# A change to a kernel

A Trainium2 kernel in raw Bass. Each change is traced through the code before it is run; then its result is given, and at the end why.

## The inputs

From the reference program:

~~~python
kernel_name = 'mk_adaln_d1_jaxref_r8_09df8c'
~~~

The reference program's inputs, by name, type and shape:

~~~text
L0_attn_x: float32 [32, 256, 128]
L0_attn_wq: float32 [128, 128]
L0_attn_wk: float32 [128, 128]
L0_attn_wv: float32 [128, 128]
L0_attn_wgq: float32 [128, 64]
L0_attn_wgk: float32 [128, 64]
L0_attn_wgv: float32 [128, 64]
L0_attn_r_out_w: float32 [64, 128]
L0_attn_gate_local_w: float32 [16, 8]
L0_attn_gate_remote_w: float32 [16, 8]
L0_attn_w_out: float32 [128, 128]
L0_ffn_gate_w1: float32 [128, 128]
L0_ffn_gate_b1: float32 [128]
L0_ffn_gate_w2: float32 [8, 128]
L0_ffn_gate_b2: float32 [8]
L0_ffn_W1: float32 [512, 128]
L0_ffn_b1: float32 [512]
L0_ffn_W2: float32 [128, 512]
L0_ffn_b2: float32 [128]
L0_ffn_TW1: float32 [8, 512, 128]
L0_ffn_Tb1: float32 [8, 512]
L0_ffn_TW2: float32 [8, 128, 512]
L0_ffn_Tb2: float32 [8, 128]
L0_c: float32 [32, 128]
L0_wmod: float32 [128, 768]
~~~

## The kernel

This version passes the check below. Parts that the changes do not touch are left out, as marked.

~~~python
from contextlib import ExitStack
import numpy as np
import concourse.bass as bass
from concourse import mybir
F32 = mybir.dt.float32
ALU = mybir.AluOpType
ACT = mybir.ActivationFunctionType
AX = mybir.AxisListType
P = 128
D = 128
H, HD = 16, 8
LH = 8
W = 32
NL = 64
E = 8
HALF = 2 * W
BIG = 1e30
def adaln_block(nc, ins, out):
    x_d = ins["L0_attn_x"]
    B, S, _ = x_d.shape
    F = ins["L0_ffn_W1"].shape[0]
    T = S // P
    NB = S // W
    BT = P // W
    POOL = S // NL
    G = H // 4
    LG = LH // 4
    J = P // E
    GB = 8
    NG = B // GB
    FC = F // P
    KW = S + W
    SCALE = float(HD) ** -0.5
    N_KBD = 16 * G
    N_VBD = 16 * 4
    with ExitStack() as ctx:
        def sb(name, shape, dt=F32):
            return ctx.enter_context(nc.sbuf_tensor(name, shape, dt))
        def sem(name):
            return ctx.enter_context(nc.semaphore(name))
        SB = [ctx.enter_context(nc.psum_tensor(f"SB{k}", [P, 512], F32)) for k in range(4)]
        WB = [ctx.enter_context(nc.psum_tensor(f"WB{k}", [P, 512], F32)) for k in range(4)]
        wq, wk = sb("wq", [P, D]), sb("wk", [P, D])
        wv = sb("wv", [P, D])
# ... lines 45 to 50 left out
        tri, tri4, w_out, wqT, wv_in, gate_cols = (early[:, k, :] for k in range(6))
        c_rows, silu_a, silu_b, silu_c, ga_sign, ga_abs = (early[0:B, k, :] for k in range(6, 12))
        gb_sign, gb_abs = early[:, 12, 0:B], early[:, 12, B:2 * B]
        PT = sb("PT", [P, G * 2 * S + 2 * P])
        wmod = PT[:, 0:6 * D]
        W1 = PT[:, 6 * D:6 * D + F].rearrange("p (c h) -> p c h", c=F // P)
        W2 = PT[:, 6 * D + F:6 * D + 2 * F]
        gate_w1, gate_w2, ga_row = (PT[0:n, 6 * D + 2 * F + k * P:6 * D + 2 * F + (k + 1) * P]
                                    for k, n in enumerate((P, E, B)))
        gate_col = sb("gate_col", [P, 2])
        gate_w1T, gate_w2T = sb("gate_w1T", [P, D]), sb("gate_w2T", [P, E])
        gate_b1, gate_b2 = sb("gate_b1", [P, 1]), sb("gate_b2", [E, 1])
        b1_col, b2_col = sb("b1_col", [P, FC]), sb("b2_col", [P, 1])
        tb1, tb2 = sb("tb1", [E, F]), sb("tb2", [E, D])
        W1T, W2T = sb("W1T", [P, F]), sb("W2T", [P, FC, D])
        TW1 = sb("TW1", [P, F // J, D])
        TW2 = sb("TW2", [P, D // J, F])
        ident = sb("ident", [P, P])
        quad = sb("quad", [P, 4])
# ... lines 70 to 72 left out
        jmask = sb("jmask", [P, J])
        gate_w = sb("gate_w", [P, 2, D])
        cur = sb("cur", [P, W])
        win = sb("win", [P, HALF])
# ... lines 77 to 79 left out
        saT, ca1T, sbT, cb1T, gbT = (sb(n, [P, B]) for n in ("saT", "ca1T", "sbT", "cb1T", "gbT"))
        GA = sb("GA", [P, B * D])
        x_all = sb("x_all", [P, B * S])
        h2T = sb("h2T", [P, B * S])
        hsum = sb("hsum", [P, B])
# ... lines 85 to 90 left out
        QT = [sb(f"QT{k}", [P, S]) for k in range(2)]
        K_ch = sb("K_ch", [P, S])
        KM = sb("KM", [P, 4, S])
        bd_scale = sb("bd_scale", [P, 4])
        KBD = sb("KBD", [P, H, KW])
        mask_rows = sb("mask_rows", [P, KW])
        GQT, GKT = sb("GQT", [P, S]), sb("GKT", [NL, NL])
        GKBD = sb("GKBD", [P, LH, NL])
        V_rows = sb("V_rows", [P, T, D])
        VBD = sb("VBD", [P, NB, 4, HD * G])
        GVBD = sb("GVBD", [P, 2, LG, W])
        mx, lmx = sb("mx", [P, 4, 8]), sb("lmx", [P, T, LH])
        PlA, PlB = sb("PlA", [P, 1, LH * W]), sb("PlB", [P, 2, LH * W])
        PL = sb("PL", [P, LG, S + P])
# ... lines 105 to 110 left out
        gT = sb("gT", [E, B])
        e_rows = sb("e_rows", [E, E, J])
        Gd = sb("Gd", [P, NG * J * GB])
        mb1T, mb2T, gmb2T = sb("mb1T", [P, FC, B]), sb("mb2T", [P, B]), sb("gmb2T", [P, B])
        mW1 = KBD[:].rearrange("p h k -> p (h k)")[:, 0:GB * F].rearrange("p (b f) -> p b f", b=GB)
        mW2 = GA[:].rearrange("p (c b h) -> p c b h", c=FC, b=GB)
# ... lines 117 to 141 left out
        (stat_d, aggr_d, eps_d, rstd_d_s, xn_d_s, x2T_done, h2T_ready, hid_done, hid_summed) = (
            sem(n) for n in ("stat_d", "aggr_d", "eps_d", "rstd_d_s", "xn_d_s", "x2T_done", "h2T_ready",
                             "hid_done", "hid_summed"))
        (g_done, g_ready, mix_done, mixed, ffn1_done, gelu_done, ffn2_done, fT_ready, fin_done, o_ready) = (
            sem(n) for n in ("g_done", "g_ready", "mix_done", "mixed", "ffn1_done", "gelu_done", "ffn2_done",
                             "fT_ready", "fin_done", "o_ready"))
        stored = [sem(f"stored{k}") for k in range(2)]
        def bc(ap, shape, *axes):
            for a in axes:
                ap = ap.unsqueeze(a)
            return ap.to_broadcast(shape)
        def at_least(eng, s, value):
            if not isinstance(value, int) or value > 0:
                eng.wait_ge(s, value)
# ... lines 156 to 162 left out
        def pipeline(eng, step, after=None):
            for it in range(4):
                step(it)
                if after is not None:
                    after(it)
            with eng.Fori(4, B) as it:
                step(it)
            for it in range(B, B + 4):
                step(it)
        def has(it, lag):
            return not isinstance(it, int) or 0 <= it - lag < B
        PT_BANKS = SB
        ga_dram = nc.dram_tensor("ga_rows", (B, D), F32, kind="Internal").ap()
        v_dram = nc.dram_tensor("v_rows", (S, 4, HD * G), F32, kind="Internal").ap()
        block = ctx.enter_context(nc.Block())
        def column(a):
            return a.rearrange("(p a) -> p a", a=1)
# ... lines 180 to 191 left out
        ] + [(b1_col[:, c:c + 1], column(ins["L0_ffn_b1"][c * P:(c + 1) * P])) for c in range(FC)] + [
            (r_out[0:NL, 0, :], ins["L0_attn_r_out_w"]), (r_out[NL:P, 1, :], ins["L0_attn_r_out_w"]),
        ]
        N_MOD, N_ATTN, N_W, N_TW = 16 * len(mod_w), 16 * len(attn_w), 16 * len(rest_w), 16 * 2 * E
        @block.sync
        def _(sp):
            def load_x(b):
                sp.dma_start(x_all[:, bass.ds(b * S, S)].rearrange("p (t d) -> p t d", t=T),
                             x_d[bass.ds(b, 1)].rearrange("b (t p) d -> p (b t) d", p=P)).then_inc(x_loaded, 16)
            def load(weights, loaded):
                for dst, src in weights:
                    sp.dma_start(dst[:] if not isinstance(dst, bass.AP) else dst, src).then_inc(loaded, 16)
            load_x(0)
            load(mod_w, mod_loaded)
            load(attn_w, attn_loaded)
            def step(it):
                if has(it, 0):
                    sp.wait_ge(x_loaded, 16 * (it + 1))
                    if not isinstance(it, int) or it + 1 < B:
                        load_x(it + 1)
                if has(it, 1):
                    sp.wait_ge(vrows_ready, it)
                    sp.dma_start(v_dram.rearrange("(t p) h n -> p t (h n)", p=P), V_rows[:]).then_inc(v_stored, 16)
                    sp.wait_ge(km_ready, it)
                    for g in range(G):
                        sp.dma_start(KBD[W * g:W * g + W, 4 * g:4 * g + 4, W:KW], KM[W * g:W * g + W]
                                     ).then_inc(kbd_loaded, 16)
                    sp.wait_ge(v_stored, 16 * it)
                    sp.wait_ge(pv_done, it)
                    for h in range(4):
                        sp.dma_start(VBD[W * h:W * h + W, :, h, :], v_dram[:, h, :].rearrange("(k c) n -> c k n", c=W)
                                     ).then_inc(vbd_loaded, 16)
            step(0)
            sp.wait_ge(zeros_ready, 1)
            load(rest_w, w_loaded)
            sp.wait_ge(zeros_ready, 2)
            sp.wait_ge(masks_ready, 1)
            for q in range(4):
                heads = slice(8, 16) if q < 2 else slice(0, 8)
                sp.dma_start(KBD[W * q:W * q + W, heads, :], bc(mask_rows[W * q:W * q + W, :], [W, 8, KW], 1)
                             ).then_inc(masks_loaded, 16)
            step(1)
            step(2)
            with sp.Fori(3, B - 1) as it:
                step(it)
            step(B - 1)
            step(B)
            with sp.Fori(0, NG) as g:
                for j in range(GB):
                    sp.wait_ge(o_ready, g * GB + (j + 1))
                    sp.dma_start(out[bass.ds(g * GB + j, 1)].rearrange("b (t p) d -> p (b t) d", p=P),
                                 o_sb[j % 2][:].rearrange("p (t d) -> p t d", t=T)).then_inc(stored[j % 2], 16)
            for k in range(2):
                sp.wait_ge(stored[k], 16 * B // 2)
        @block.gpsimd
        def _(pool):
            nc.gpsimd.memset(ident[:], 0.0).then_inc(mask_ready, 1)
            pool.wait_ge(mask_ready, 1)
            nc.gpsimd.affine_select(out=ident[:], in_=ident[:], compare_op=ALU.not_equal, fill=1.0, base=0,
                                    pattern=[[-1, P]], channel_multiplier=1).then_inc(mask_ready, 1)
            nc.gpsimd.memset(minus_half[:], -0.5).then_inc(mask_ready, 1)
            nc.gpsimd.memset(eps_row[:], 1e-5).then_inc(mask_ready, 1)
            nc.gpsimd.memset(r_out[:], 0.0).then_inc(zeros_ready, 1)
            pool.wait_ge(mask_ready, 4)
            def inv_std(b, aggr, mv, ve, eps, rstd, rstd_s):
                pool.wait_ge(aggr, T * (b + 1))
                nc.gpsimd.tensor_tensor(ve[:], mv[:, :, 1], eps_row[:], ALU.add).then_inc(eps, 1)
                pool.wait_ge(eps, b + 1)
                nc.gpsimd.tensor_tensor(rstd[:], ve[:], minus_half[:], ALU.pow).then_inc(rstd_s, 1)
            def step(it):
                if has(it, 1):
                    b = it - 1
                    pool.wait_ge(k_ready, b + 1)
                    nc.gpsimd.tensor_tensor(KM[:], bc(K_ch[:], [P, 4, S], 1), bc(bd_scale[:], [P, 4, S], 2), ALU.mult
                                            ).then_inc(km_ready, 1)
                if has(it, 0):
                    inv_std(it, aggr_a, mv_a, ve_a, eps_a, rstd_a, rstd_a_s)
                if has(it, 4):
                    inv_std(it - 4, aggr_d, mv_d, ve_d, eps_d, rstd_d, rstd_d_s)
                if has(it, 1):
                    b = it - 1
                    pool.wait_ge(gq_ready, 2 * (b + 1))
                    nc.gpsimd.tensor_tensor(GKBD[0:NL], bc(GKT[:], [NL, LH, NL], 1),
                                            bc(head[0:NL, 0:LH], [NL, LH, NL], 2), ALU.mult).then_inc(gkbd_ready, 1)
                if has(it, 3):
                    b = it - 3
                    pool.wait_ge(yga_ready, b + 1)
                    xb = x_all[:, bass.ds(b * S, S)]
                    nc.gpsimd.tensor_tensor(xb, xb, y_ga[:], ALU.add).then_inc(x1_ready, 1)
                if has(it, 2):
                    b = it - 2
                    pool.wait_ge(ag_ready, b + 1)
                    pool.wait_ge(remg_ready, b + 1)
                    at_least(pool, y_done, b)
                    nc.gpsimd.tensor_tensor(attT[:], a_gated[:], rem_g[:], ALU.add).then_inc(att_ready, 1)
            def after(it):
                if it == 0:
                    nc.gpsimd.memset(tri[:], 1.0).then_inc(mask_ready, 1)
                    pool.wait_ge(mask_ready, 5)
                    nc.gpsimd.affine_select(out=tri[:], in_=tri[:], compare_op=ALU.is_ge, fill=0.0, base=0,
                                            pattern=[[-1, P]], channel_multiplier=1).then_inc(mask_ready, 1)
                    nc.gpsimd.memset(KBD[:], 0.0).then_inc(zeros_ready, 1)
                    nc.gpsimd.memset(VBD[:], 0.0).then_inc(pv_done, 1)
                    pool.wait_ge(head_ready, 1)
                if it == 1:
                    pool.wait_ge(ga_ready, 1)
                    pool.dma_start(ga_dram, ga_row).then_inc(ga_stored, 16)
                    pool.wait_ge(ga_stored, 16)
                    pool.dma_start(GA[:], bc(ga_dram.rearrange("b d -> (b d)"), [P, B * D], 0)).then_inc(ga_loaded, 16)
                for e in (2 * it, 2 * it + 1):
                    pool.dma_start(TW1[J * e:J * e + J], ins["L0_ffn_TW1"][e].rearrange("(i j) h -> j i h", j=J)
                                   ).then_inc(tw_loaded, 16)
                    pool.dma_start(TW2[J * e:J * e + J], ins["L0_ffn_TW2"][e].rearrange("(i j) f -> j i f", j=J)
                                   ).then_inc(tw_loaded, 16)
            pipeline(pool, step, after)
        @block.scalar
        def _(act):
# ... lines 309 to 315 left out
            def step(it):
# ... lines 317 to 353 left out
                if has(it, 4):
# ... lines 355 to 359 left out
                    nc.scalar.activation(SB[1][:, 0:S], SB[1][:, 0:S], ACT.Relu, bias=gate_b1[:],
                                         accum_out=hsum[:, bass.ds(b, 1)]).then_inc(hid_summed, 1)
                if has(it, 0):
                    act.wait_ge(xT_done, it + 1)
                    at_least(act, hp_ready, it)
                    if isinstance(it, int) and it == 0:
                        act.wait_ge(mod_ready, 1)
                    nc.scalar.activation(hT[:], SB[0][:, 0:S], ACT.Identity, scale=ca1T[:, bass.ds(it, 1)],
                                         bias=saT[:, bass.ds(it, 1)]).then_inc(hT_ready, 1)
                if has(it, 1):
                    b = it - 1
# ... lines 371 to 379 left out
            def after(it):
                if it == 0:
                    act.wait_ge(wqT_done, 1)
                    nc.scalar.copy(wqT, SB[1][:, 0:D]).then_inc(wqT_ready, 1)
                    act.wait_ge(gate_w_done, 1)
                    for k in range(2):
                        nc.scalar.copy(gate_w[:, k, :].rearrange("p (h d) -> p h d", d=HD),
                                       bc(SB[2][:, k * H:(k + 1) * H], [P, H, HD], 2)).then_inc(gate_w_ready, 1)
                if it == 1:
                    act.wait_ge(wT_done, 1)
                    nc.scalar.copy(W1T[:], WB[3][:]).then_inc(wT_ready, 1)
                    act.wait_ge(wT_done, 2)
                    nc.scalar.copy(W2T[:].rearrange("p c h -> p (c h)"), WB[3][:]).then_inc(wT_ready, 1)
                    act.wait_ge(wT_done, 3)
                    nc.scalar.copy(gate_w1T[:], WB[3][:, 0:P]).then_inc(wT_ready, 1)
                    nc.scalar.copy(gate_w2T[:], WB[3][:, P:P + E]).then_inc(wT_ready, 1)
# ... lines 396 to 406 left out
        def _(dve):
            n = [0]
            chain = sem("setup_chain")
            def then(ins_):
                n[0] += 1
                ins_.then_inc(chain, 1)
                dve.wait_ge(chain, n[0])
            dve.wait_ge(silu_exp, 1)
            then(nc.vector.tensor_scalar(silu_b[:], silu_a[:], 1.0, None, ALU.add))
            then(nc.vector.reciprocal(silu_c[:], silu_b[:]))
            nc.vector.tensor_tensor(silu_b[:], silu_c[:], c_rows[:], ALU.mult).then_inc(silu_ready, 1)
            dve.wait_ge(mask_ready, 2)
            then(nc.vector.tensor_reduce(quad[:], ident[:].rearrange("p (h c) -> p h c", h=4), AX.X, ALU.add))
            then(nc.vector.tensor_reduce(head[:], ident[:].rearrange("p (h d) -> p h d", d=HD), AX.X, ALU.add))
            then(nc.vector.tensor_reduce(bd_scale[:], head[:].rearrange("p (g h) -> p h g", h=4), AX.X, ALU.add))
            then(nc.vector.tensor_scalar(bd_scale[:], bd_scale[:], SCALE, None, ALU.mult))
            nc.vector.memset(wait_carrier[:], 0.0).then_inc(head_ready, 1)
            dve.wait_ge(mod_done, 1)
            for dst, k, add in ((saT, 0, 0.0), (ca1T, 1, 1.0), (sbT, 2, 0.0), (cb1T, 3, 1.0)):
                then(nc.vector.tensor_scalar(dst[:], WB[0][:, k * B:(k + 1) * B], add, None, ALU.add))
            nc.vector.memset(wait_carrier[:], 0.0).then_inc(mod_ready, 1)
            def stats(src, st, stat, mv, aggr, b):
                for t in range(T):
                    nc.vector.bn_stats(st[:, t, :], src[:, t * D:(t + 1) * D]).then_inc(stat, 1)
# ... lines 431 to 459 left out
            def step(it):
# ... lines 461 to 467 left out
                    dve.wait_ge(rstd_a_s, it + 1)
                    at_least(dve, xT_done, it)
                    normed(x_all[:, bass.ds(it * S, S)], mv_a, rstd_a, xn_a, xn_a_s)
                if has(it, 4):
                    b = it - 4
                    dve.wait_ge(rstd_d_s, b + 1)
                    at_least(dve, x2T_done, b)
# ... lines 475 to 526 left out
                        if k < 3:
                            maximum(b, k + 1)
                        lowered(b, k)
            def after(it):
                if it == 0:
                    dve.wait_ge(attn_loaded, N_ATTN)
                    then(nc.vector.tensor_copy(wv[:].rearrange("p (h d g) -> p g h d", h=4, d=HD),
                                               wv_in[:].rearrange("p (g h d) -> p g h d", g=G, h=4)))
                    then(nc.vector.tensor_tensor(gate_cols[:, 0:2 * H].rearrange("p (k h) -> p k h", k=2), bc(head[:], [P, 2, H], 1),
                                                 bc(gate_col[:], [P, 2, H], 2), ALU.mult))
                    nc.vector.tensor_scalar(w_out_half[:], w_out[:], 0.5, None, ALU.mult).then_inc(attn_w_ready, 1)
                    for g, sign, size, dst in ((WB[2][0:B, 0:D], ga_sign, ga_abs, ga_row), (WB[2][:, P:P + B], gb_sign, gb_abs, gbT)):
                        then(nc.vector.tensor_scalar(sign[:], g, 0.0, 2.0, ALU.is_ge, ALU.mult))
                        then(nc.vector.scalar_tensor_tensor(size[:], sign[:], -1.0, g, ALU.add, ALU.mult))
                        then(nc.vector.tensor_scalar(size[:], size[:], 0.25, None, ALU.max))
                        then(nc.vector.scalar_tensor_tensor(dst[:], sign[:], -1.0, size[:], ALU.add, ALU.mult))
                    nc.vector.memset(wait_carrier[:], 0.0).then_inc(ga_ready, 1)
                    dve.wait_ge(mask_ready, 6)
                    then(nc.vector.tensor_copy(ones_bd[:].rearrange("p (h d) -> p h d", h=4), bc(quad[:], [P, 4, HD], 2)))
                    then(nc.vector.tensor_scalar(pool_bd[:], ones_bd[:], 1.0 / POOL, None, ALU.mult))
                    then(nc.vector.tensor_tensor(tri4[:].rearrange("p (k c) -> p k c", k=4), tri[:].rearrange("p (k c) -> p k c", k=4),
                                                 bc(quad[:], [P, 4, W], 2), ALU.mult))
                    then(nc.vector.tensor_reduce(cur[:], tri4[:].rearrange("p (k c) -> p c k", k=4), AX.X, ALU.add))
                    then(nc.vector.tensor_scalar(win[:, 0:W], cur[:], -BIG, None, ALU.mult))
                    then(nc.vector.tensor_scalar(win[:, W:HALF], cur[:], 1.0, BIG, ALU.subtract, ALU.mult))
                    for q in range(4):
                        rows = slice(W * q, W * q + W)
                        first = 0 if q % 2 == 0 else W
                        then(nc.vector.tensor_copy(mask_rows[rows, first:first + S].rearrange("p (k j) -> p k j", j=HALF),
                                                   bc(win[rows, :], [W, S // HALF, HALF], 1)))
                        if q % 2 == 0:
                            then(nc.vector.tensor_copy(mask_rows[rows, S:KW], win[rows, 0:W]))
                            then(nc.vector.memset(mask_rows[rows, 0:W], -BIG))
                        else:
                            then(nc.vector.tensor_copy(mask_rows[rows, 0:W], win[rows, W:HALF]))
                    for k, half in ((0, slice(64, P)), (1, slice(0, 64))):
                        then(nc.vector.tensor_copy(QT[k][half, :].rearrange("p (n j) -> p n j", j=64), bc(ident[half, half], [64, S // 64, 64], 1)))
                    then(nc.vector.tensor_copy(GQT[NL:P, :].rearrange("p (n k) -> p n k", k=POOL), bc(ident[NL:P, NL:P], [NL, NL, POOL], 2)))
                    then(nc.vector.tensor_scalar(GKBD[NL:P], bc(tri[NL:P, NL:P], [NL, LH, NL], 1), 1.0, BIG, ALU.subtract, ALU.mult))
                    then(nc.vector.tensor_copy(e_rows[:], bc(ident[0:E, 0:E], [E, E, J], 2)))
                    then(nc.vector.tensor_reduce(jmask[:], ident[:].rearrange("p (e j) -> p j e", j=J), AX.X, ALU.add))
                    nc.vector.memset(wait_carrier[:], 0.0).then_inc(masks_ready, 1)
            pipeline(dve, step, after)
            dve.wait_ge(g_done, 1)
            nc.vector.tensor_scalar(gT[:], SB[0][0:E, 0:B], 1.0 / S, gate_b2[:], ALU.mult, ALU.add).then_inc(g_ready, 1)
            dve.wait_ge(g_done, 2)
            for g in range(NG):
                nc.vector.tensor_tensor(Gd[:, g * J * GB:(g + 1) * J * GB].rearrange("p (j b) -> p j b", j=J),
                                        bc(SB[1][:, g * GB:(g + 1) * GB], [P, J, GB], 1), bc(jmask[:], [P, J, GB], 2),
                                        ALU.mult).then_inc(g_ready, 1)
            dve.wait_ge(g_done, 3)
            for c in range(FC):
                nc.vector.tensor_scalar(mb1T[:, c, :], SB[2][:, c * B:(c + 1) * B], b1_col[:, c:c + 1], None, ALU.add
                                        ).then_inc(g_ready, 1)
            then(nc.vector.tensor_scalar(mb2T[:], SB[2][:, FC * B:(FC + 1) * B], b2_col[:], None, ALU.add))
            nc.vector.tensor_tensor(gmb2T[:], mb2T[:], gbT[:], ALU.mult).then_inc(g_ready, 1)
            def mixed_rows(g, m):
                dve.wait_ge(mix_done, g * 16 + (m + 1))
                psum = (WB if m < 8 else SB)[m % 4][:].rearrange("p (r b) -> p r b", b=GB)
                if m < 8:
                    dst = mW1[:, :, m * 64:(m + 1) * 64].rearrange("p b r -> p r b")
                    base = W1T[:, m * 64:(m + 1) * 64]
                else:
                    c, half = divmod(m - 8, 2)
                    dst = mW2[:, c, :, half * 64:half * 64 + 64].rearrange("p b r -> p r b")
                    base = W2T[:, c, half * 64:half * 64 + 64]
                nc.vector.tensor_tensor(dst, psum, bc(base, [P, 64, GB], 2), ALU.add).then_inc(mixed, 1)
            def out_row(g, j):
                dve.wait_ge(fin_done, g * GB + (j + 1))
                if j >= 2:
                    dve.wait_ge(stored[j % 2], g * (16 * GB // 2) + 16 * (j // 2))
                nc.vector.tensor_tensor(o_sb[j % 2][:], SB[2 + j % 2][:, 0:S], x_all[:, bass.ds((g * GB + j) * S, S)],
                                        ALU.add).then_inc(o_ready, 1)
            def group(g, last):
                for m in range(8, 16):
                    mixed_rows(g, m)
                for j in range(GB):
                    dve.wait_ge(ffn2_done, g * GB + (j + 1))
                    if j >= 2:
                        dve.wait_ge(fin_done, g * GB + (j - 1))
                    nc.vector.tensor_scalar(fT[j % 2][:], SB[j % 2][:, 0:S], gbT[:, bass.ds(g * GB + j, 1)],
                                            gmb2T[:, bass.ds(g * GB + j, 1)], ALU.mult, ALU.add).then_inc(fT_ready, 1)
                    if not last and j >= GB - 2:
                        for m in range(4 * (j - GB + 2), 4 * (j - GB + 3)):
                            mixed_rows(g + 1, m)
                    if j >= 1:
                        out_row(g, j - 1)
                out_row(g, GB - 1)
                for k in range(2):
                    dve.wait_ge(stored[k], (g + 1) * (16 * GB // 2))
            dve.wait_ge(g_ready, 1 + NG + FC + 1)
            for m in range(8):
                mixed_rows(0, m)
            with dve.Fori(0, NG - 1) as g:
                group(g, False)
            group(NG - 1, True)
        @block.tensor
        def _(pe):
# ... lines 625 to 749 left out
            def step(it):
                if has(it, 1):
                    projections(it)
                if has(it, 2):
                    latent_T(it)
                    probs_T(it)
                    latent_values(it)
                if has(it, 1):
                    latent_value_rows(it)
                if has(it, 3):
                    b = it - 3
                    pe.wait_ge(att_ready, b + 1)
                    bank_free(pe, it, (1, vrows_ready, 1, 1))
                    for t in range(T):
                        last = mm(WB[3][:, t * P:(t + 1) * P], attT[:, t * P:(t + 1) * P], w_out_half[:], start=True,
                                  stop=True)
                    last.then_inc(y_done, 1)
                if has(it, 4):
                    pe.wait_ge(xn_d_s, T * (it - 4 + 1))
                    bank_free(pe, it, (2, pt_copied, 4, 1), (5, h2T_ready, 1, 1))
                    for t in range(T):
                        last = nc.tensor.transpose(SB[0][:, t * P:(t + 1) * P], xn_d[:, t, :], ident[:])
                    last.then_inc(x2T_done, 1)
                if has(it, 2):
                    values(it)
                    pe.wait_ge(remn_ready, it - 2 + 1)
                    bank_free(pe, it, (3, yga_ready, 1, 1), (1, vrows_ready, 1, 1))
                    for t in range(T):
                        last = mm(WB[3][:, t * P:(t + 1) * P], r_out[:, t, :], rem_n[:], start=True, stop=True)
                    last.then_inc(rem_done, 1)
                if has(it, 4):
                    b = it - 4
                    pe.wait_ge(h2T_ready, b + 1)
                    bank_free(pe, it, (2, pt_copied, 4, 2), (5, hid_summed, 1, 1))
                    mm(SB[1][:, 0:S], gate_w1T[:], h2T[:, bass.ds(b * S, S)], start=True, stop=True
                       ).then_inc(hid_done, 1)
                if has(it, 0):
                    pe.wait_ge(xn_a_s, T * (it + 1))
                    bank_free(pe, it, (4, h2T_ready, 1, 1), (2, pt_copied, 4, 1), (1, hT_ready, 1, 1))
                    for t in range(T):
                        last = nc.tensor.transpose(SB[0][:, t * P:(t + 1) * P], xn_a[:, t, :], ident[:])
                    last.then_inc(xT_done, 1)
                if has(it, 1):
                    latent_scores(it)
                    scores(it)
            def after(it):
                if it == 0:
                    pe.wait_ge(attn_loaded, N_ATTN)
                    nc.tensor.transpose(SB[1][:, 0:D], wq[:], ident[:]).then_inc(wqT_done, 1)
                    pe.wait_ge(wqT_ready, 1)
                    pe.wait_ge(attn_w_ready, 1)
                    mm(SB[2][:, 0:2 * H], wqT, gate_cols[:, 0:2 * H], start=True, stop=True).then_inc(gate_w_done, 1)
                if it == 1:
                    pe.wait_ge(w_loaded, N_W)
                    pe.wait_ge(vrows_ready, 1)
                    for c in range(FC):
                        last = nc.tensor.transpose(WB[3][:, c * P:(c + 1) * P], W1[:, c, :], ident[:])
                    last.then_inc(wT_done, 1)
                    pe.wait_ge(wT_ready, 1)
                    for c in range(FC):
                        last = nc.tensor.transpose(WB[3][:, c * P:(c + 1) * P], W2[:, c * P:(c + 1) * P], ident[:])
                    last.then_inc(wT_done, 1)
                    pe.wait_ge(wT_ready, 2)
                    nc.tensor.transpose(WB[3][:, 0:P], gate_w1, ident[:])
                    nc.tensor.transpose(WB[3][:, P:P + E], gate_w2, ident[0:E, 0:E]).then_inc(wT_done, 1)
            pipeline(pe, step, after)
            pe.wait_ge(hid_summed, B)
            pe.wait_ge(yga_ready, B)
            mm(SB[0][0:E, 0:B], gate_w2T[:], hsum[:], start=True, stop=True).then_inc(g_done, 1)
            pe.wait_ge(g_ready, 1)
            mm(SB[1][:, 0:B], e_rows[:].rearrange("e k j -> e (k j)"), gT[:], start=True, stop=True).then_inc(g_done, 1)
            for c in range(FC):
                mm(SB[2][:, c * B:(c + 1) * B], tb1[:, c * P:(c + 1) * P], gT[:], start=True, stop=True)
            mm(SB[2][:, FC * B:(FC + 1) * B], tb2[:], gT[:], start=True, stop=True).then_inc(g_done, 1)
            def mix(g, m):
                for k in range(4):
                    if m < 8:
                        lhsT = TW1[:, 4 * m + k, :]
                    else:
                        c, half = divmod(m - 8, 2)
                        lhsT = TW2[:, 4 * half + k, c * P:(c + 1) * P]
                    last = mm((WB if m < 8 else SB)[m % 4][:, k * P:(k + 1) * P], lhsT,
                              Gd[:, bass.ds(g * (J * GB), J * GB)], start=True, stop=True)
                last.then_inc(mix_done, 1)
            def ffn1(g, j):
                if j < 2:
                    pe.wait_ge(mixed, g * 16 + 8)
                else:
                    pe.wait_ge(gelu_done, g * (FC * GB) + FC * (j - 1))
                for c in range(FC):
                    last = mm(WB[2 * (j % 2) + c // 2][:, (c % 2) * S:(c % 2 + 1) * S], mW1[:, j, c * P:(c + 1) * P],
                              h2T[:, bass.ds((g * GB + j) * S, S)], start=True, stop=True)
                last.then_inc(ffn1_done, 1)
# ... lines 843 to 855 left out
                for t in range(T):
                    last = nc.tensor.transpose(SB[2 + j % 2][:, t * P:(t + 1) * P], fT[j % 2][:, t * P:(t + 1) * P], ident[:])
                last.then_inc(fin_done, 1)
            def group(g, last):
                for m in range(8, 16):
                    if m >= 12:
                        pe.wait_ge(mixed, g * 16 + (m - 3))
                    mix(g, m)
                for j in range(GB):
                    ffn2(g, j)
                    if j + 2 < GB:
                        ffn1(g, j + 2)
                    if not last and j == GB - 2:
                        for m in range(4):
                            if m % 2 == 0:
                                pe.wait_ge(gelu_done, g * (FC * GB) + FC * (GB - 1 + m // 2))
                            mix(g + 1, m)
                    if not last and j == GB - 1:
                        for m in range(4, 8):
                            pe.wait_ge(mixed, g * 16 + (16 + m - 3))
                            mix(g + 1, m)
                    if j >= 1:
                        final_T(g, j - 1)
                final_T(g, GB - 1)
                if not last:
                    ffn1(g + 1, 0)
                    ffn1(g + 1, 1)
                    pe.wait_ge(o_ready, (g + 1) * GB)
            pe.wait_ge(tw_loaded, N_TW)
            pe.wait_ge(g_ready, 1 + NG + FC + 1)
            for m in range(8):
                if m >= 4:
                    pe.wait_ge(mixed, m - 3)
                mix(0, m)
            ffn1(0, 0)
            ffn1(0, 1)
            with pe.Fori(0, NG - 1) as g:
                group(g, False)
            group(NG - 1, True)
_NAMES = ["L0_attn_x", "L0_attn_wq", "L0_attn_wk", "L0_attn_wv", "L0_attn_wgq", "L0_attn_wgk", "L0_attn_wgv",
# ... lines 896 to 898 left out
def kernel(**inputs):
# ... lines 900 to 902 left out
    arrays, ins = {}, {}
    for name in _NAMES:
        a = np.ascontiguousarray(inputs[name])
        arrays[f"in_{name}"] = a
        ins[name] = nc.dram_tensor(f"in_{name}", a.shape, mybir.dt.from_np(a.dtype), kind="ExternalInput").ap()
    x = arrays["in_L0_attn_x"]
    out = nc.dram_tensor("out_x", x.shape, mybir.dt.from_np(x.dtype), kind="ExternalOutput").ap()
# ... lines 910 to 913 left out
~~~

## The check

Each version is built for the chip and then run in the instruction-level simulator with its race detector on. The run must end, and the outputs must be finite and agree with the reference within bounds. A version can fail by a data race, a semaphore race, a deadlock, NaN or inf, wrong values, a read of memory that it has not written, or a refusal by the build. The simulator fills memory that was never written with NaN and refuses most reads of bytes that still belong to an earlier tile.

## Change 1, to the kernel above

~~~diff
--- before.py
+++ after.py
@@ -169,6 +169,8 @@
                 step(it)
             for it in range(B, B + 4):
                 step(it)
+                if after is not None:
+                    after(it)
         def has(it, lag):
             return not isinstance(it, int) or 0 <= it - lag < B
         PT_BANKS = SB
@@ -192,6 +194,8 @@
         ] + [(b1_col[:, c:c + 1], column(ins["L0_ffn_b1"][c * P:(c + 1) * P])) for c in range(FC)] + [
             (r_out[0:NL, 0, :], ins["L0_attn_r_out_w"]), (r_out[NL:P, 1, :], ins["L0_attn_r_out_w"]),
         ]
+        N_G0 = 1 + 1 + FC + 1
+        N_G = N_G0 + 1 + (NG - 1) + FC + 1
         N_MOD, N_ATTN, N_W, N_TW = 16 * len(mod_w), 16 * len(attn_w), 16 * len(rest_w), 16 * 2 * E
         @block.sync
         def _(sp):
@@ -252,7 +256,17 @@
             nc.gpsimd.memset(minus_half[:], -0.5).then_inc(mask_ready, 1)
             nc.gpsimd.memset(eps_row[:], 1e-5).then_inc(mask_ready, 1)
             nc.gpsimd.memset(r_out[:], 0.0).then_inc(zeros_ready, 1)
-            pool.wait_ge(mask_ready, 4)
+            nc.gpsimd.memset(tri[:], 1.0).then_inc(mask_ready, 1)
+            nc.gpsimd.memset(KBD[:], 0.0).then_inc(zeros_ready, 1)
+            pool.wait_ge(mask_ready, 5)
+            nc.gpsimd.affine_select(out=tri[:], in_=tri[:], compare_op=ALU.is_ge, fill=0.0, base=0,
+                                    pattern=[[-1, P]], channel_multiplier=1).then_inc(mask_ready, 1)
+            nc.gpsimd.memset(VBD[:], 0.0).then_inc(pv_done, 1)
+            def load_experts(e):
+                pool.dma_start(TW1[J * e:J * e + J], ins["L0_ffn_TW1"][e].rearrange("(i j) h -> j i h", j=J)
+                               ).then_inc(tw_loaded, 16)
+                pool.dma_start(TW2[J * e:J * e + J], ins["L0_ffn_TW2"][e].rearrange("(i j) f -> j i f", j=J)
+                               ).then_inc(tw_loaded, 16)
             def inv_std(b, aggr, mv, ve, eps, rstd, rstd_s):
                 pool.wait_ge(aggr, T * (b + 1))
                 nc.gpsimd.tensor_tensor(ve[:], mv[:, :, 1], eps_row[:], ALU.add).then_inc(eps, 1)
@@ -286,23 +300,15 @@
                     nc.gpsimd.tensor_tensor(attT[:], a_gated[:], rem_g[:], ALU.add).then_inc(att_ready, 1)
             def after(it):
                 if it == 0:
-                    nc.gpsimd.memset(tri[:], 1.0).then_inc(mask_ready, 1)
-                    pool.wait_ge(mask_ready, 5)
-                    nc.gpsimd.affine_select(out=tri[:], in_=tri[:], compare_op=ALU.is_ge, fill=0.0, base=0,
-                                            pattern=[[-1, P]], channel_multiplier=1).then_inc(mask_ready, 1)
-                    nc.gpsimd.memset(KBD[:], 0.0).then_inc(zeros_ready, 1)
-                    nc.gpsimd.memset(VBD[:], 0.0).then_inc(pv_done, 1)
                     pool.wait_ge(head_ready, 1)
                 if it == 1:
                     pool.wait_ge(ga_ready, 1)
                     pool.dma_start(ga_dram, ga_row).then_inc(ga_stored, 16)
                     pool.wait_ge(ga_stored, 16)
                     pool.dma_start(GA[:], bc(ga_dram.rearrange("b d -> (b d)"), [P, B * D], 0)).then_inc(ga_loaded, 16)
-                for e in (2 * it, 2 * it + 1):
-                    pool.dma_start(TW1[J * e:J * e + J], ins["L0_ffn_TW1"][e].rearrange("(i j) h -> j i h", j=J)
-                                   ).then_inc(tw_loaded, 16)
-                    pool.dma_start(TW2[J * e:J * e + J], ins["L0_ffn_TW2"][e].rearrange("(i j) f -> j i f", j=J)
-                                   ).then_inc(tw_loaded, 16)
+                if 1 <= it < 4:
+                    for e in range(E * (it - 1) // 3, E * it // 3):
+                        load_experts(e)
             pipeline(pool, step, after)
         @block.scalar
         def _(act):
@@ -363,7 +369,7 @@
                     act.wait_ge(xT_done, it + 1)
                     at_least(act, hp_ready, it)
                     if isinstance(it, int) and it == 0:
-                        act.wait_ge(mod_ready, 1)
+                        act.wait_ge(mod_ready, 4)
                     nc.scalar.activation(hT[:], SB[0][:, 0:S], ACT.Identity, scale=ca1T[:, bass.ds(it, 1)],
                                          bias=saT[:, bass.ds(it, 1)]).then_inc(hT_ready, 1)
                 if has(it, 1):
@@ -407,24 +413,26 @@
         def _(dve):
             n = [0]
             chain = sem("setup_chain")
-            def then(ins_):
+            def beside(ins_):
                 n[0] += 1
                 ins_.then_inc(chain, 1)
+            def then(ins_):
+                beside(ins_)
                 dve.wait_ge(chain, n[0])
             dve.wait_ge(silu_exp, 1)
             then(nc.vector.tensor_scalar(silu_b[:], silu_a[:], 1.0, None, ALU.add))
             then(nc.vector.reciprocal(silu_c[:], silu_b[:]))
             nc.vector.tensor_tensor(silu_b[:], silu_c[:], c_rows[:], ALU.mult).then_inc(silu_ready, 1)
             dve.wait_ge(mask_ready, 2)
-            then(nc.vector.tensor_reduce(quad[:], ident[:].rearrange("p (h c) -> p h c", h=4), AX.X, ALU.add))
+            beside(nc.vector.tensor_reduce(quad[:], ident[:].rearrange("p (h c) -> p h c", h=4), AX.X, ALU.add))
             then(nc.vector.tensor_reduce(head[:], ident[:].rearrange("p (h d) -> p h d", d=HD), AX.X, ALU.add))
             then(nc.vector.tensor_reduce(bd_scale[:], head[:].rearrange("p (g h) -> p h g", h=4), AX.X, ALU.add))
             then(nc.vector.tensor_scalar(bd_scale[:], bd_scale[:], SCALE, None, ALU.mult))
             nc.vector.memset(wait_carrier[:], 0.0).then_inc(head_ready, 1)
-            dve.wait_ge(mod_done, 1)
-            for dst, k, add in ((saT, 0, 0.0), (ca1T, 1, 1.0), (sbT, 2, 0.0), (cb1T, 3, 1.0)):
-                then(nc.vector.tensor_scalar(dst[:], WB[0][:, k * B:(k + 1) * B], add, None, ALU.add))
-            nc.vector.memset(wait_carrier[:], 0.0).then_inc(mod_ready, 1)
+            def modulation():
+                dve.wait_ge(mod_done, 1)
+                for dst, k, add in ((saT, 0, 0.0), (ca1T, 1, 1.0), (sbT, 2, 0.0), (cb1T, 3, 1.0)):
+                    nc.vector.tensor_scalar(dst[:], WB[0][:, k * B:(k + 1) * B], add, None, ALU.add).then_inc(mod_ready, 1)
             def stats(src, st, stat, mv, aggr, b):
                 for t in range(T):
                     nc.vector.bn_stats(st[:, t, :], src[:, t * D:(t + 1) * D]).then_inc(stat, 1)
@@ -468,6 +476,8 @@
                     dve.wait_ge(rstd_a_s, it + 1)
                     at_least(dve, xT_done, it)
                     normed(x_all[:, bass.ds(it * S, S)], mv_a, rstd_a, xn_a, xn_a_s)
+                    if isinstance(it, int) and it == 0:
+                        modulation()
                 if has(it, 4):
                     b = it - 4
                     dve.wait_ge(rstd_d_s, b + 1)
@@ -527,10 +537,48 @@
                         if k < 3:
                             maximum(b, k + 1)
                         lowered(b, k)
+            def mixed_rows(g, m):
+                dve.wait_ge(mix_done, g * 16 + (m + 1))
+                psum = (WB if m < 8 else SB)[m % 4][:].rearrange("p (r b) -> p r b", b=GB)
+                if m < 8:
+                    dst = mW1[:, :, m * 64:(m + 1) * 64].rearrange("p b r -> p r b")
+                    base = W1T[:, m * 64:(m + 1) * 64]
+                else:
+                    c, half = divmod(m - 8, 2)
+                    dst = mW2[:, c, :, half * 64:half * 64 + 64].rearrange("p b r -> p r b")
+                    base = W2T[:, c, half * 64:half * 64 + 64]
+                nc.vector.tensor_tensor(dst, psum, bc(base, [P, 64, GB], 2), ALU.add).then_inc(mixed, 1)
+            def experts(g0, g1, done):
+                cols = slice(g0 * GB, g1 * GB)
+                n_b = (g1 - g0) * GB
+                dve.wait_ge(g_done, done + 1)
+                nc.vector.tensor_scalar(gT[:, cols], WB[2][0:E, 0:n_b] if g0 == 0 else SB[0][0:E, 0:n_b], 1.0 / S,
+                                        gate_b2[:], ALU.mult, ALU.add).then_inc(g_ready, 1)
+                dve.wait_ge(g_done, done + 2)
+                rows, biases = (WB[2], SB[3]) if g0 == 0 else (SB[1], SB[2])
+                for g in range(g0, g1):
+                    nc.vector.tensor_tensor(Gd[:, g * J * GB:(g + 1) * J * GB].rearrange("p (j b) -> p j b", j=J),
+                                            bc(rows[:, (g - g0) * GB:(g - g0 + 1) * GB], [P, J, GB], 1),
+                                            bc(jmask[:], [P, J, GB], 2), ALU.mult).then_inc(g_ready, 1)
+                dve.wait_ge(g_done, done + 3)
+                for c in range(FC):
+                    nc.vector.tensor_scalar(mb1T[:, c, cols], biases[:, c * n_b:(c + 1) * n_b], b1_col[:, c:c + 1], None,
+                                            ALU.add).then_inc(g_ready, 1)
+                then(nc.vector.tensor_scalar(mb2T[:, cols], biases[:, FC * n_b:(FC + 1) * n_b], b2_col[:], None, ALU.add))
+                nc.vector.tensor_tensor(gmb2T[:, cols], mb2T[:, cols], gbT[:, cols], ALU.mult).then_inc(g_ready, 1)
             def after(it):
+                if it == B + 1:
+                    experts(0, 1, 0)
+                if it == B + 2:
+                    for m in range(2):
+                        mixed_rows(0, m)
+                if it == B + 3:
+                    for m in range(2, 8):
+                        mixed_rows(0, m)
+                    experts(1, NG, 3)
                 if it == 0:
                     dve.wait_ge(attn_loaded, N_ATTN)
-                    then(nc.vector.tensor_copy(wv[:].rearrange("p (h d g) -> p g h d", h=4, d=HD),
+                    beside(nc.vector.tensor_copy(wv[:].rearrange("p (h d g) -> p g h d", h=4, d=HD),
                                                wv_in[:].rearrange("p (g h d) -> p g h d", g=G, h=4)))
                     then(nc.vector.tensor_tensor(gate_cols[:, 0:2 * H].rearrange("p (k h) -> p k h", k=2), bc(head[:], [P, 2, H], 1),
                                                  bc(gate_col[:], [P, 2, H], 2), ALU.mult))
@@ -547,50 +595,26 @@
                     then(nc.vector.tensor_tensor(tri4[:].rearrange("p (k c) -> p k c", k=4), tri[:].rearrange("p (k c) -> p k c", k=4),
                                                  bc(quad[:], [P, 4, W], 2), ALU.mult))
                     then(nc.vector.tensor_reduce(cur[:], tri4[:].rearrange("p (k c) -> p c k", k=4), AX.X, ALU.add))
-                    then(nc.vector.tensor_scalar(win[:, 0:W], cur[:], -BIG, None, ALU.mult))
+                    beside(nc.vector.tensor_scalar(win[:, 0:W], cur[:], -BIG, None, ALU.mult))
                     then(nc.vector.tensor_scalar(win[:, W:HALF], cur[:], 1.0, BIG, ALU.subtract, ALU.mult))
                     for q in range(4):
                         rows = slice(W * q, W * q + W)
                         first = 0 if q % 2 == 0 else W
-                        then(nc.vector.tensor_copy(mask_rows[rows, first:first + S].rearrange("p (k j) -> p k j", j=HALF),
+                        beside(nc.vector.tensor_copy(mask_rows[rows, first:first + S].rearrange("p (k j) -> p k j", j=HALF),
                                                    bc(win[rows, :], [W, S // HALF, HALF], 1)))
                         if q % 2 == 0:
                             then(nc.vector.tensor_copy(mask_rows[rows, S:KW], win[rows, 0:W]))
                             then(nc.vector.memset(mask_rows[rows, 0:W], -BIG))
                         else:
-                            then(nc.vector.tensor_copy(mask_rows[rows, 0:W], win[rows, W:HALF]))
+                            beside(nc.vector.tensor_copy(mask_rows[rows, 0:W], win[rows, W:HALF]))
                     for k, half in ((0, slice(64, P)), (1, slice(0, 64))):
-                        then(nc.vector.tensor_copy(QT[k][half, :].rearrange("p (n j) -> p n j", j=64), bc(ident[half, half], [64, S // 64, 64], 1)))
-                    then(nc.vector.tensor_copy(GQT[NL:P, :].rearrange("p (n k) -> p n k", k=POOL), bc(ident[NL:P, NL:P], [NL, NL, POOL], 2)))
-                    then(nc.vector.tensor_scalar(GKBD[NL:P], bc(tri[NL:P, NL:P], [NL, LH, NL], 1), 1.0, BIG, ALU.subtract, ALU.mult))
-                    then(nc.vector.tensor_copy(e_rows[:], bc(ident[0:E, 0:E], [E, E, J], 2)))
+                        beside(nc.vector.tensor_copy(QT[k][half, :].rearrange("p (n j) -> p n j", j=64), bc(ident[half, half], [64, S // 64, 64], 1)))
+                    beside(nc.vector.tensor_copy(GQT[NL:P, :].rearrange("p (n k) -> p n k", k=POOL), bc(ident[NL:P, NL:P], [NL, NL, POOL], 2)))
+                    beside(nc.vector.tensor_scalar(GKBD[NL:P], bc(tri[NL:P, NL:P], [NL, LH, NL], 1), 1.0, BIG, ALU.subtract, ALU.mult))
+                    beside(nc.vector.tensor_copy(e_rows[:], bc(ident[0:E, 0:E], [E, E, J], 2)))
                     then(nc.vector.tensor_reduce(jmask[:], ident[:].rearrange("p (e j) -> p j e", j=J), AX.X, ALU.add))
                     nc.vector.memset(wait_carrier[:], 0.0).then_inc(masks_ready, 1)
             pipeline(dve, step, after)
-            dve.wait_ge(g_done, 1)
-            nc.vector.tensor_scalar(gT[:], SB[0][0:E, 0:B], 1.0 / S, gate_b2[:], ALU.mult, ALU.add).then_inc(g_ready, 1)
-            dve.wait_ge(g_done, 2)
-            for g in range(NG):
-                nc.vector.tensor_tensor(Gd[:, g * J * GB:(g + 1) * J * GB].rearrange("p (j b) -> p j b", j=J),
-                                        bc(SB[1][:, g * GB:(g + 1) * GB], [P, J, GB], 1), bc(jmask[:], [P, J, GB], 2),
-                                        ALU.mult).then_inc(g_ready, 1)
-            dve.wait_ge(g_done, 3)
-            for c in range(FC):
-                nc.vector.tensor_scalar(mb1T[:, c, :], SB[2][:, c * B:(c + 1) * B], b1_col[:, c:c + 1], None, ALU.add
-                                        ).then_inc(g_ready, 1)
-            then(nc.vector.tensor_scalar(mb2T[:], SB[2][:, FC * B:(FC + 1) * B], b2_col[:], None, ALU.add))
-            nc.vector.tensor_tensor(gmb2T[:], mb2T[:], gbT[:], ALU.mult).then_inc(g_ready, 1)
-            def mixed_rows(g, m):
-                dve.wait_ge(mix_done, g * 16 + (m + 1))
-                psum = (WB if m < 8 else SB)[m % 4][:].rearrange("p (r b) -> p r b", b=GB)
-                if m < 8:
-                    dst = mW1[:, :, m * 64:(m + 1) * 64].rearrange("p b r -> p r b")
-                    base = W1T[:, m * 64:(m + 1) * 64]
-                else:
-                    c, half = divmod(m - 8, 2)
-                    dst = mW2[:, c, :, half * 64:half * 64 + 64].rearrange("p b r -> p r b")
-                    base = W2T[:, c, half * 64:half * 64 + 64]
-                nc.vector.tensor_tensor(dst, psum, bc(base, [P, 64, GB], 2), ALU.add).then_inc(mixed, 1)
             def out_row(g, j):
                 dve.wait_ge(fin_done, g * GB + (j + 1))
                 if j >= 2:
@@ -614,9 +638,7 @@
                 out_row(g, GB - 1)
                 for k in range(2):
                     dve.wait_ge(stored[k], (g + 1) * (16 * GB // 2))
-            dve.wait_ge(g_ready, 1 + NG + FC + 1)
-            for m in range(8):
-                mixed_rows(0, m)
+            dve.wait_ge(g_ready, N_G)
             with dve.Fori(0, NG - 1) as g:
                 group(g, False)
             group(NG - 1, True)
@@ -792,35 +814,6 @@
                 if has(it, 1):
                     latent_scores(it)
                     scores(it)
-            def after(it):
-                if it == 0:
-                    pe.wait_ge(attn_loaded, N_ATTN)
-                    nc.tensor.transpose(SB[1][:, 0:D], wq[:], ident[:]).then_inc(wqT_done, 1)
-                    pe.wait_ge(wqT_ready, 1)
-                    pe.wait_ge(attn_w_ready, 1)
-                    mm(SB[2][:, 0:2 * H], wqT, gate_cols[:, 0:2 * H], start=True, stop=True).then_inc(gate_w_done, 1)
-                if it == 1:
-                    pe.wait_ge(w_loaded, N_W)
-                    pe.wait_ge(vrows_ready, 1)
-                    for c in range(FC):
-                        last = nc.tensor.transpose(WB[3][:, c * P:(c + 1) * P], W1[:, c, :], ident[:])
-                    last.then_inc(wT_done, 1)
-                    pe.wait_ge(wT_ready, 1)
-                    for c in range(FC):
-                        last = nc.tensor.transpose(WB[3][:, c * P:(c + 1) * P], W2[:, c * P:(c + 1) * P], ident[:])
-                    last.then_inc(wT_done, 1)
-                    pe.wait_ge(wT_ready, 2)
-                    nc.tensor.transpose(WB[3][:, 0:P], gate_w1, ident[:])
-                    nc.tensor.transpose(WB[3][:, P:P + E], gate_w2, ident[0:E, 0:E]).then_inc(wT_done, 1)
-            pipeline(pe, step, after)
-            pe.wait_ge(hid_summed, B)
-            pe.wait_ge(yga_ready, B)
-            mm(SB[0][0:E, 0:B], gate_w2T[:], hsum[:], start=True, stop=True).then_inc(g_done, 1)
-            pe.wait_ge(g_ready, 1)
-            mm(SB[1][:, 0:B], e_rows[:].rearrange("e k j -> e (k j)"), gT[:], start=True, stop=True).then_inc(g_done, 1)
-            for c in range(FC):
-                mm(SB[2][:, c * B:(c + 1) * B], tb1[:, c * P:(c + 1) * P], gT[:], start=True, stop=True)
-            mm(SB[2][:, FC * B:(FC + 1) * B], tb2[:], gT[:], start=True, stop=True).then_inc(g_done, 1)
             def mix(g, m):
                 for k in range(4):
                     if m < 8:
@@ -856,6 +849,57 @@
                 for t in range(T):
                     last = nc.tensor.transpose(SB[2 + j % 2][:, t * P:(t + 1) * P], fT[j % 2][:, t * P:(t + 1) * P], ident[:])
                 last.then_inc(fin_done, 1)
+            def experts(g0, g1, ready):
+                cols = slice(g0 * GB, g1 * GB)
+                n_b = (g1 - g0) * GB
+                pe.wait_ge(hid_summed, g1 * GB)
+                bank = WB[2] if g0 == 0 else SB[0]
+                mm(bank[0:E, 0:n_b], gate_w2T[:], hsum[:, cols], start=True, stop=True).then_inc(g_done, 1)
+                pe.wait_ge(g_ready, ready + 1)
+                rows, biases = (WB[2], SB[3]) if g0 == 0 else (SB[1], SB[2])
+                mm(rows[:, 0:n_b], e_rows[:].rearrange("e k j -> e (k j)"), gT[:, cols], start=True, stop=True
+                   ).then_inc(g_done, 1)
+                for c in range(FC):
+                    mm(biases[:, c * n_b:(c + 1) * n_b], tb1[:, c * P:(c + 1) * P], gT[:, cols], start=True, stop=True)
+                mm(biases[:, FC * n_b:(FC + 1) * n_b], tb2[:], gT[:, cols], start=True, stop=True).then_inc(g_done, 1)
+            def after(it):
+                if it == B + 1:
+                    pe.wait_ge(tg_ready, B)
+                    experts(0, 1, 0)
+                if it == B + 2:
+                    pe.wait_ge(tw_loaded, N_TW)
+                    pe.wait_ge(g_ready, N_G0)
+                    pe.wait_ge(yga_ready, B)
+                    for m in range(4):
+                        mix(0, m)
+                if it == B + 3:
+                    for m in range(4, 8):
+                        pe.wait_ge(mixed, m - 3)
+                        mix(0, m)
+                    experts(1, NG, N_G0)
+                    ffn1(0, 0)
+                    ffn1(0, 1)
+                    pe.wait_ge(g_ready, N_G)
+                if it == 0:
+                    pe.wait_ge(attn_loaded, N_ATTN)
+                    nc.tensor.transpose(SB[1][:, 0:D], wq[:], ident[:]).then_inc(wqT_done, 1)
+                    pe.wait_ge(wqT_ready, 1)
+                    pe.wait_ge(attn_w_ready, 1)
+                    mm(SB[2][:, 0:2 * H], wqT, gate_cols[:, 0:2 * H], start=True, stop=True).then_inc(gate_w_done, 1)
+                if it == 1:
+                    pe.wait_ge(w_loaded, N_W)
+                    pe.wait_ge(vrows_ready, 1)
+                    for c in range(FC):
+                        last = nc.tensor.transpose(WB[3][:, c * P:(c + 1) * P], W1[:, c, :], ident[:])
+                    last.then_inc(wT_done, 1)
+                    pe.wait_ge(wT_ready, 1)
+                    for c in range(FC):
+                        last = nc.tensor.transpose(WB[3][:, c * P:(c + 1) * P], W2[:, c * P:(c + 1) * P], ident[:])
+                    last.then_inc(wT_done, 1)
+                    pe.wait_ge(wT_ready, 2)
+                    nc.tensor.transpose(WB[3][:, 0:P], gate_w1, ident[:])
+                    nc.tensor.transpose(WB[3][:, P:P + E], gate_w2, ident[0:E, 0:E]).then_inc(wT_done, 1)
+            pipeline(pe, step, after)
             def group(g, last):
                 for m in range(8, 16):
                     if m >= 12:
@@ -881,14 +925,6 @@
                     ffn1(g + 1, 0)
                     ffn1(g + 1, 1)
                     pe.wait_ge(o_ready, (g + 1) * GB)
-            pe.wait_ge(tw_loaded, N_TW)
-            pe.wait_ge(g_ready, 1 + NG + FC + 1)
-            for m in range(8):
-                if m >= 4:
-                    pe.wait_ge(mixed, m - 3)
-                mix(0, m)
-            ffn1(0, 0)
-            ffn1(0, 1)
             with pe.Fori(0, NG - 1) as g:
                 group(g, False)
             group(NG - 1, True)
~~~

### Trace

1. Hunks in order.
- `pipeline`: `after(it)` also runs for B..B+3, on Pool, Act, DVE and PE.
- Constants `N_G0`, `N_G`.
- Pool: `tri`, `KBD`, `VBD` setup moves ahead of the pipeline (`mask_ready`, `zeros_ready`, `pv_done`); expert loads move to it = 1..3 (`tw_loaded`).
- Act: `mod_ready` threshold 1 becomes 4.
- DVE: `beside` increments `chain` without waiting; `modulation()` moves into step(0), reading WB[0].
- DVE: `experts` and `mixed_rows` run in `after` at B+1..B+3 (WB[2], SB[3], SB[0..2], `gT`, `Gd`, `mb1T`, `mb2T`, `gmb2T`, `mW1`). Several setup `then` become `beside`.
- DVE and PE tails removed; PE gets `experts`, `mix(0, m)` and `ffn1(0, .)` in `after`.

2. Sizes. `mW2` covers GA as FC*GB*D. `W1T` copied from a whole bank gives F = 512, FC = 4. The view needs B*D = 4*8*128, so B = 32 and NG = 4. `ffn1` puts 2*S columns in one bank, fitting S = 256: T = 2, KW = 288.

3. Does the extra `after` repeat old work? Pool's branches are `it == 0`, `it == 1`, `1 <= it < 4`: none holds at 32..35. Act's printed branches are 0 and 1. Nothing repeats in what is printed.

4. Pool setup. `mask_ready` goes ident memset 1, select 2, `minus_half` 3, `eps_row` 4, tri memset 5, then the wait for 5, then select 6. The removed wait for 4 is covered by 5, ahead of `inv_std`. `zeros_ready` is 1 from `r_out`, 2 from `KBD`, the same order as before; sync loads `rest_w` after 1 and writes KBD after 2. `pv_done` 1 is still the VBD memset, which sync needs at it = 1. Could another core's stale bytes be read? The tri select runs after the wait for 5. `early` is allocated in lines left out; the printed old order already put the tri, KBD and VBD writes next to each other with DVE reading `tri` later without holding those memsets, so an overlap of `early` with KBD or VBD is not suggested, and no other overlap can be judged.

5. Expert loads: it = 1 gives 0,1; it = 2 gives 2..4; it = 3 gives 5..7. That is 8 experts, two DMAs each, 256 = `N_TW`. The consumer waits for the full total, so partial DMA counts do not matter.

6. Modulation. DVE waits `mod_done` 1, then four `tensor_scalar` each increment `mod_ready`. Act waits for 4 before reading `ca1T` and `saT`, so all four vectors have landed. Could this deadlock? DVE reaches it after `normed` for 0, needing Pool's rstd; PE's modulation work needs `silu_ready`, given earlier on DVE. No cycle is visible. WB[0] reuse by projections is unprinted, but hT of sample 0 follows `mod_ready` 4.

7. `beside`, since same-engine order on DVE does not make a write visible.
- `quad`, then `head`: the following `then` waits for n = both.
- `wv` copy is followed by the `gate_cols` `then`, ahead of `attn_w_ready`.
- `win` halves: the second `then` covers the first before `mask_rows` reads `win`.
- `mask_rows`, q even: columns 0:256 `beside`, 256:288 `then`, and only then the memset of 0:32. The overlapping pair is separated by that wait. q odd: columns 32:288 and 0:32 are disjoint.
- `QT`, `GQT`, `GKBD`, `e_rows` have separate destinations; the closing `jmask` `then` waits for the whole count before `masks_ready`.
All dependencies remain held.

8. `g_ready` counts. experts(0,1): gT 1, Gd 2, mb1T 3..6, gmb2T 7 = `N_G0` = 1+1+4+1. experts(1,4): gT 8, Gd 9..11, mb1T 12..15, gmb2T 16. `N_G` = 7+1+3+4+1 = 16. PE waits `ready + 1`, thus 1 and 8. `g_done` is 1,2,3 then 4,5,6, matching DVE's `done` of 0 and 3.

9. Column slices. For group 0, n_b = 8; the biases use 40 columns. For the rest n_b = 24; the biases use 120. Gd uses (g-g0)*8 with g = 1..3. `gT[:, 0:8]` and `gT[:, 8:32]` are disjoint. The matmuls take fp32 SBUF operands and PSUM outputs, all legal; DVE's outputs are in SBUF.

10. Is `hsum` ready? PE waits `hid_summed` 8 at B+1 and 32 at B+3. The first batch reads columns 0:8 while Act adds later columns: disjoint.

11. Banks at B+1. WB[2] takes the gate result, DVE reads it, then `g_ready` 1 lets PE overwrite it with rows: ordered. SB[3] takes biases while DVE may read WB[2]: different banks. Who read WB[2] and SB[3] last for sample 31? PE waits `tg_ready` 32 first, and `values` follows the PT copies, but those bodies are left out. Nothing printed contradicts the two choices.

12. Banks at B+2. mix(0, 0..3) writes WB[0..3]. Step B+2 has waited `att_ready` 32, which follows `ag_ready` and `remg_ready`, so the readers of values and remainder are done. WB[3]'s y is covered by `yga_ready` 32; WB[2]'s rows by `g_ready` 7. Closed.

13. Banks at B+3. x2T goes to SB[0], read by Act, with `h2T_ready` awaited before hid; hid in SB[1] is covered by `hid_summed` 32. Both lie ahead of experts(1, NG) on SB[0], SB[1]. SB[2] had its last use in the pipeline's attention work, in left-out lines, already needed for `att_ready`.

14. `mW1` is KBD. DVE writes it after `mix_done`, which PE raises after the scores of sample 31, issued at it = 32; matmuls complete in program order. The KBD DMAs of that sample have to precede its scores. Group 1 rewrites follow `gelu_done` as before. `mW2` on GA is touched only in `group`, after the last `yga_ready`.

15. Deadlock across the tail. DVE after(B+1) needs `g_done` 1..3 from PE after(B+1), which needs `g_ready` 1 in turn: alternating, no cycle. DVE after(B+2) needs `mix_done` 1, 2; PE gives them after `g_ready` 7 and `yga_ready` 32, both from earlier DVE work. At B+3 DVE drains rows 2..7 while PE's mix 4..7 needs at most `mixed` 4; then experts(1) on both; then PE passes `ffn1` with `mixed` 8, already given, and `g_ready` 16. DVE waits `mix_done` only up to 8.

16. Act's tail lines are left out. Would a `g_ready` threshold of the old total 10 be harmful? At 10, `mb1T[:, c, 0:8]` (counts 3..6) exists. Group 1's bias columns come by count 15, and PE's wait for 16 precedes group 1's ffn1. Harmless. The removed waits (`hid_summed` B, `yga_ready` B, `tw_loaded`, `g_ready`) all reappear. DVE's bias columns from `rest_w` stay ordered through PE's `N_W` wait and `g_done`.

17. Weighing. No fault follows from printed lines. The riskiest new access is the early use of WB[2] and SB[3] at B+1, guarded by `pe.wait_ge(tg_ready, B)` for WB[2] and by `values` following the PT copies for SB[3], with their last readers in left-out code; were that insufficient, a data race would come first. The forecast is a pass.

Verdict before the run: it passes the check (chance of passing: 80 in 100).

### Result

The version passed the check.

## Why change 1 passed

A near version failed with a data race:

~~~text
RaceCondition: Single-core race (core 0)
WRITE(mask_rows) without proper synchronization with prior op WRITE(mask_rows) which is DVE instruction #39, but this WRITE is only synchronized with DVE instructions through #38.
Prior Instruction I-1035 : DVE TensorCopy wait:S[setup_chain]>=22 out=[dt.float32@mask_rows_set:[[288, 32], [1, 256]]] in=[dt.float32@win_set:[[64, 32], [0, 4], [1, 64]]]  update:S[setup_chain]++1
Current Instruction I-1037 : DVE Memset out=[dt.float32@mask_rows_set:[[288, 32], [1, 32]]] mode=Const constant=4048155338  update:S[setup_chain]++1
~~~

From that version to this one:

~~~diff
--- before.py
+++ after.py
@@ -556,5 +556,5 @@
                                         gate_b2[:], ALU.mult, ALU.add).then_inc(g_ready, 1)
                 dve.wait_ge(g_done, done + 2)
-                rows, biases = (WB[2], WB[2][:, n_b:]) if g0 == 0 else (SB[1], SB[2][:])
+                rows, biases = (WB[2], SB[3]) if g0 == 0 else (SB[1], SB[2])
                 for g in range(g0, g1):
                     nc.vector.tensor_tensor(Gd[:, g * J * GB:(g + 1) * J * GB].rearrange("p (j b) -> p j b", j=J),
@@ -604,5 +604,5 @@
                                                    bc(win[rows, :], [W, S // HALF, HALF], 1)))
                         if q % 2 == 0:
-                            beside(nc.vector.tensor_copy(mask_rows[rows, S:KW], win[rows, 0:W]))
+                            then(nc.vector.tensor_copy(mask_rows[rows, S:KW], win[rows, 0:W]))
                             then(nc.vector.memset(mask_rows[rows, 0:W], -BIG))
                         else:
@@ -857,5 +857,5 @@
                 mm(bank[0:E, 0:n_b], gate_w2T[:], hsum[:, cols], start=True, stop=True).then_inc(g_done, 1)
                 pe.wait_ge(g_ready, ready + 1)
-                rows, biases = (WB[2], WB[2][:, n_b:]) if g0 == 0 else (SB[1], SB[2][:])
+                rows, biases = (WB[2], SB[3]) if g0 == 0 else (SB[1], SB[2])
                 mm(rows[:, 0:n_b], e_rows[:].rearrange("e k j -> e (k j)"), gT[:, cols], start=True, stop=True
                    ).then_inc(g_done, 1)
~~~

The easiest place to break is `mask_rows`, where the change replaces some `then` calls by `beside`, which increments `setup_chain` without waiting. For even q, `first` is 0. The first copy writes columns 0:256, the second writes `S:KW` (256:288), and the memset rewrites 0:32. Copy and memset overlap, and the memset must win.

This version keeps `then(nc.vector.tensor_copy(mask_rows[rows, S:KW], win[rows, 0:W]))`. Its `dve.wait_ge(chain, n[0])` counts the earlier `beside` copy too, so both copies are complete before the memset.

The near version had `beside` on that line. It also kept the first group's biases in `WB[2]` beside `rows`, where this version uses `SB[3]`; the message says nothing of that difference, and whether it would have failed is not shown. Its message names exactly this pair: TensorCopy I-1035 writes `[1, 256]` of `mask_rows`, Memset I-1037 writes `[1, 32]`, and the latter is synchronized only through DVE instruction #38, while the copy is #39. For odd q the ranges 32:288 and 0:32 are disjoint, so `beside` is enough there.

The rule comes from the message: two overlapping writes on DVE need a wait or an explicit drain between them, program order notwithstanding. The Trainium skill's VectorE page measures same-engine reads after writes without a semaphore as stale; it does not measure two overlapping writes. Harm from this pair on a chip is not run.

The trace in hindsight. The forecast was right. Step 7 decided it: it names the overlapping pair and says the copy of 256:288 is `then`, "and only then the memset of 0:32". Steps 6, 11, 12, 13 and 16 rest partly on left-out lines: PE's modulation work, the last readers of WB[2], SB[3] and SB[2], and Act's tail. Step 4 guesses that `early` does not overlap KBD or VBD. The pass settles these for the simulator's check only. The message's 288-column row agrees with step 2's KW.

To carry over. When waits between setup instructions on VectorE are thinned out, compare the rows and columns of every unwaited write with the later writes and reads of the same tensor, and keep one counted wait before any that overlaps in both.
